# A change to a kernel

A Trainium2 kernel in raw Bass. Each change is traced through the code before it is run; then its result is given, and at the end why.

## The inputs

The reference program's inputs, by name, type and shape:

~~~text
x: float32 [4, 512, 512]
ctx_2048: float32 [4, 512, 512]
g_xattn: float32 [2]
g_ffn: float32 [2]
L0_xattn_w: float32 [512]
L0_xattn_u: float32 [512]
L0_ffn_w1: float32 [2048, 512]
L0_ffn_w2: float32 [2048, 512]
L0_ffn_w3: float32 [512, 2048]
L1_xattn_wq: float32 [512, 512]
L1_xattn_bq: float32 [512]
L1_xattn_wkv: float32 [1024, 512]
L1_xattn_bkv: float32 [1024]
L1_xattn_wp: float32 [512, 512]
L1_xattn_bp: float32 [512]
L1_ffn_gamma: float32 [512]
L1_ffn_W: float32 [512, 512]
~~~

## The kernel

This version passes the check below. Parts that the changes do not touch are left out, as marked.

~~~python
from contextlib import ExitStack
import concourse.bass as bass
# ... lines 3 to 8 stand in the diff
P = 128
BATCH, SEQ, D = 4, 512, 512
TOK = BATCH * SEQ // P
TB = SEQ // P
DB = D // P
FF = 2048
FB = FF // P
# ... lines 16 to 18 left out
HEADS, DH = 16, 32
HG = P // DH
SCALE = DH ** -0.5
RND = 12582912.0
XUP = 1024.0
WUP = 256.0
LN_EPS = 1e-5
def up_to(eng, sem, value):
    if isinstance(value, int) and value <= 0:
        return
    eng.wait_ge(sem, value)
class Chain:
    def __init__(self, eng, sem):
        self.eng, self.sem, self.base, self.n = eng, sem, 0, 0
    def link(self, ins):
        ins.then_inc(self.sem, 1)
        self.n += 1
        self.eng.wait_ge(self.sem, self.base + self.n)
    def turn(self, per_turn, k):
        self.before, self.per_turn = self.base + self.n, per_turn
        self.base, self.n = self.before + per_turn * k, 0
    def turns_over(self, turns):
        assert self.n == self.per_turn, (self.n, self.per_turn)
        self.base, self.n = self.before + turns * self.per_turn, 0
def flamingo_kernel(nc, x, ctx_2048, g_xattn, g_ffn, w, u, w1, w2, w3, wq, bq, wkv, bkv, wp, bp, gamma, wl, out):
    stack = ExitStack()
    with stack:
        def sb(name, shape, dt):
            return stack.enter_context(nc.sbuf_tensor(name, shape, dt))
        def sem(name):
            return stack.enter_context(nc.semaphore(name))
        x_rows = x.rearrange("b (t p) d -> p (b t) d", p=P)
        out_rows = out.rearrange("b (t p) d -> p (b t) d", p=P)
        ctx_rows = ctx_2048.rearrange("b (t p) d -> b p t d", p=P)
# ... lines 53 to 58 left out
        X = sb("X", [P, TOK, D], F32)
        WQT = sb("WQT", [P, DB, D], F16)
        WPT = sb("WPT", [P, DB, D], F16)
        WLT = sb("WLT", [P, DB, D], F16)
        id32 = sb("id32", [P, P], F32)
        id16 = sb("id16", [P, P], F16)
        ones = sb("ones", [P, P], F32)
        bv_all = sb("bv_all", [P, D], F32)
        bp_all = sb("bp_all", [P, D], F32)
        gam_all = sb("gam_all", [P, D], F32)
        swp_all = sb("swp_all", [P, D], F32)
        vec = sb("vec", [P, 64], F32)
# ... lines 71 to 92 stand in the diff
        W3T = A[:, 16384:24576].rearrange("p (k c) -> p k c", k=FB)
        wkv_raw = A[:, 0:8192].bitcast(F32)
        wkv_hi, wkv_lo = A[:, 8192:12288], A[:, 12288:16384]
# ... lines 96 to 98 left out
        B = sb("B", [P, NB], F16)
        used = [0]
        def part(count, dt, pat=None, **kw):
            n16 = count * (2 if dt == F32 else 1)
            a = B[:, used[0]:used[0] + n16]
            used[0] += n16
            assert used[0] <= NB, used[0]
            if dt == F32:
                a = a.bitcast(F32)
            return a.rearrange(pat, **kw) if pat else a
        WKVH = part(DB * 2 * D, F16, "p (k c) -> p k c", k=DB)
        WKVL = part(DB * 2 * D, F16, "p (k c) -> p k c", k=DB)
        CTX = part(TB * D, F32, "p (t d) -> p t d", t=TB)
        XN = part(TB * D, F32, "p (t d) -> p t d", t=TB)
        VT = part(DB * SEQ, F32, "p (k s) -> p k s", k=DB)
        CH = part(DB * SEQ, F16, "p (k s) -> p k s", k=DB)
        CL = part(DB * SEQ, F16, "p (k s) -> p k s", k=DB)
# ... lines 116 to 125 stand in the diff
        VO = [part(512, F32) for _ in range(2)]
        ints = [XN[:, 0:2, :].rearrange("p t d -> p (t d)").bitcast(F16).rearrange("p (k d) -> p k d", k=DB),
                XN[:, 2:4, :].rearrange("p t d -> p (t d)").bitcast(F16).rearrange("p (k d) -> p k d", k=DB),
                CH]
        wl_raw = VT
# ... lines 131 to 144 left out
        PR = [A[:, 16384 + 1024 * n:16384 + 1024 * (n + 1)].bitcast(F32) for n in range(8)]
        QALL = part(2 * DB * TOK * P, F16, "p (h k s) -> p h k s", h=2, k=DB)
        LX, LI = part(D, F32), part(D, F16)
        LT = part(D, F16, "p (k t) -> p k t", k=DB)
        SXB, DIAG = part(P, F32), part(P, F32)
        QF, QB = part(D, F32, "p (k t) -> p k t", k=DB), part(D, F32, "p (k t) -> p k t", k=DB)
        QM, QSC, QR = part(4, F32), part(4, F32), part(4, F32)
        VB = part(TB * D, F32, "p (t d) -> p t d", t=TB)
        NMX = part(16, F32, "p (t j) -> p t j", t=TB)
        NHL = part(32, F16, "p (t h j) -> p t h j", t=TB, h=2)
        CT = part(512, F16)
        OT, SM = part(512, F32), part(512, F32)
        RDEN = part(16, F32)
        sc3 = part(64, F32, "p (n t) -> p n t", t=TB)
        FV, FR, ZM, ZAM, ZR, ZSC = (sc3[:, n, 0:2] for n in range(6))
        OM, OSC, OR, OST = (part(TOK, F32) for _ in range(4))
# ... lines 161 to 166 left out
        OIT = part(2 * D, F16, "p (n t) -> p n t", t=P)
        RO = part(2 * D, F32, "p (t d) -> p t d", t=2)
        Z = part(2 * D, F32, "p (t d) -> p t d", t=2)
        ZI = part(2 * D, F16, "p (t d) -> p t d", t=2)
        ZT = part(2 * D, F16, "p (n t) -> p n t", t=P)
        k_dram = nc.dram_tensor("k_parts", (BATCH, 2, D, SEQ), F16, kind="Internal").ap()
# ... lines 173 to 178 stand in the diff
        piece_in = [sem("piece_in0"), sem("piece_in1")]
        dve_step, act_step, pool_step = sem("dve_step"), sem("act_step"), sem("pool_step")
        vec_ps = sem("vec_ps")
        vec_dve, vec_act = sem("vec_dve"), sem("vec_act")
        stats_ready, rstd_ready = sem("stats_ready"), sem("rstd_ready")
        wkv_hi_done, wkv_lo_done, ints_done = sem("wkv_hi_done"), sem("wkv_lo_done"), sem("ints_done")
# ... lines 185 to 194 stand in the diff
        st2, rstd2, xhl = sem("st2"), sem("rstd2"), sem("xhl")
        pxn_done, xt_done, xu_done, lx_done = sem("pxn_done"), sem("xt_done"), sem("xu_done"), sem("lx_done")
# ... lines 197 to 231 left out
        def batches(eng, turn_):
            turn_(0, True, False)
            with eng.Fori(1, BATCH - 1) as b:
                turn_(b, False, False)
            turn_(BATCH - 1, False, True)
        def there(u):
            return not isinstance(u, int) or u >= 0
        def following(b, g):
            return (b, g + 1) if g < DB - 1 else (b + 1, 0)
        def x_turned(eng, k, a):
            eng.wait_ge(xT_in[a], (k + 1) * 16)
        def preceding(b, g):
            return (b, g - 1) if g else (b - 1, DB - 1)
        block = stack.enter_context(nc.Block())
        @block.sync
        def _(sp):
            for to, frm in ((vrows[0:4, :], by_block(w)), (vrows[4:8, :], by_block(u)), (vrows[8:12, :], by_block(bq)),
# ... lines 249 to 252 left out
                sp.dma_start(to, frm).then_inc(small_in, 16)
            sp.dma_start(wkv_raw.rearrange("p (k d) -> p k d", d=D), tiled(wkv)).then_inc(wkv_in, 16)
            sp.dma_start(X[:, 0:TB, :], x_rows[:, 0:TB, :]).then_inc(x_in[0], 16)
            sp.dma_start(CTX, ctx_rows[0]).then_inc(ctx_in, 16)
            sp.dma_start(wq_raw, tiled(wq)).then_inc(wqp_in, 16)
            sp.dma_start(wp_raw, tiled(wp)).then_inc(wqp_in, 16)
# ... lines 259 to 298 stand in the diff
            def turn_x(i, a):
                sp.wait_ge(xhi, i + 1)
# ... lines 301 to 351 left out
            def store(s, live):
                if live(s - LAG):
                    u = s - LAG
                    sp.wait_ge(z_added, u + 1)
                    sp.dma_start(out_rows[:, bass.ds(u * 2, 2), :], X[:, bass.ds(u * 2, 2), :]).then_inc(out_done, 16)
# ... lines 357 to 359 left out
        def _(pool):
            step = Chain(pool, pool_step)
            for t in (id32, id16):
                step.link(nc.gpsimd.memset(t[:, :], 0.0))
                nc.gpsimd.affine_select(out=t[:, :], in_=t[:, :], compare_op=ALU.not_equal, fill=1.0, base=0,
                                        pattern=[[-1, P]], channel_multiplier=1).then_inc(consts_set, 1)
            nc.gpsimd.memset(ones[:, :], 1.0).then_inc(consts_set, 1)
            nc.gpsimd.memset(eps[:, 0:4], LN_EPS)
# ... lines 368 to 382 stand in the diff
                pool.wait_ge(ctx_hi, s + 1)
                pool.wait_ge(ctx_vt, s + 1)
# ... lines 385 to 412 stand in the diff
                        up_to(pool, k_out[k % 2], 16 * (2 * b + k // 2))
                    else:
# ... lines 415 to 430 stand in the diff
                step.link(nc.gpsimd.tensor_tensor(rs1[:, 0:1], rs1[:, 0:1], half[:, 0:1], ALU.pow))
                step.link(nc.gpsimd.tensor_tensor(nm1[:, 0:1], mv1[:, 0, 0:1], rs1[:, 0:1], ALU.mult))
                nc.gpsimd.tensor_tensor(sh1[:, 0:1], held[:, 1:2], nm1[:, 0:1], ALU.subtract).then_inc(rstd2, 1)
            def prep_lo(i):
                pool.wait_ge(xhl, i + 1)
                pool.wait_ge(xhi, i + 1)
                nc.gpsimd.tensor_tensor(PHL[:, 1, :], PD, PHL[:, 0, :], ALU.subtract).then_inc(xlo, 1)
            def lo_part(i, j):
# ... lines 439 to 442 left out
                nc.gpsimd.tensor_tensor(HLb[j][:, 1, :], Db[j % 2], HLb[j][:, 0, :], ALU.subtract).then_inc(lo_done, 1)
            def q_rstd(u):
# ... lines 445 to 448 left out
                nc.gpsimd.tensor_tensor(sh1[:, 1:2], held[:, 1:2], nm1[:, 1:2], ALU.subtract).then_inc(rstd3, 1)
# ... lines 450 to 453 left out
            def x_bias(u):
                pool.wait_ge(qs3, u + 1)
                rows = X[:, bass.ds(u, 1), :].rearrange("p a d -> p (a d)")
                nc.gpsimd.tensor_tensor(rows, rows, bp_all[:, :], ALU.add).then_inc(x_biased, 1)
            def q_low(u):
                pool.wait_ge(q_hi, u + 1)
                nc.gpsimd.tensor_tensor(held[:, 0:1], held[:, 1:2], held[:, 1:2], ALU.add)
                cols = bass.ds(u * P, P)
# ... lines 462 to 504 left out
            def add_weights(b, first, last):
                for g in range(DB):
                    n = b * DB + g
                    for t in (1, 2):
                        for j in range(HG):
# ... lines 510 to 514 left out
                            nc.gpsimd.tensor_tensor(ACC[j], PR[j] if t == 1 else ACC[j], PR[(HG * t + j) % 8],
                                                    ALU.add).then_inc(acc_done, 1)
            batches(pool, add_weights)
            def out_step(s, live):
# ... lines 519 to 521 left out
                if live(s - 1):
# ... lines 523 to 528 left out
                    rows = X[:, bass.ds(u * 2, 2), :]
                    nc.gpsimd.tensor_tensor(rows, rows, RO, ALU.add).then_inc(x3_ready, 1)
            pipeline(pool, out_step)
        @block.scalar
        def _(act):
            step = Chain(act, act_step)
# ... lines 535 to 542 stand in the diff
                act.wait_ge(small_turned, g + 1)
                nc.scalar.copy(turned_rows(g), bank_rows(g)).then_inc(small_out_act, 1)
            act.wait_ge(swp_ps, 1)
            nc.scalar.copy(swp_all[:, :], bank[7][:, :]).then_inc(small_out_act, 1)
            act.wait_ge(vec_act, 2)
            act.wait_ge(consts_set, 4)
            def high_context(b):
                for k in range(DB):
                    act.wait_ge(vT_ps, b * DB + k + 1)
                    if k == 0:
# ... lines 553 to 596 stand in the diff
                                         scale=1.0 / WUP).then_inc(key_f, 1)
                    act.wait_ge(key_f, s + 1)
                    if isinstance(b, int):
                        up_to(act, k_out[k % 2], 16 * (2 * b + k // 2))
# ... lines 601 to 608 stand in the diff
                    for n in range(3):
                        ins = nc.scalar.activation(JUNK, wst[k % 2][:, n, :], ACT.Abs,
                                                   accum_out=absw[:, n, bass.ds(s, 1)])
                        if n < 2:
                            step.link(ins)
# ... lines 614 to 629 stand in the diff
                act.wait_ge(rstd2, i + 1)
                up_to(act, xt_done, i)
                nc.scalar.activation(PXN, row(i), ACT.Identity, bias=sh1[:, 0:1], scale=rs1[:, 0:1]).then_inc(pxn_done, 1)
            def prep_round(i):
                act.wait_ge(xt_done, i + 1)
                nc.scalar.activation(PT, PT, ACT.Copy, bias=RND).then_inc(xu_done, 1)
            def prep_hi(i):
                act.wait_ge(xhl, i + 1)
                nc.scalar.copy(PHL[:, 0, :], PD).then_inc(xhi, 1)
            def silu(c, q):
                act.wait_ge(a_ps, c + 1)
                up_to(act, h_done, c - 1)
                nc.scalar.activation(SAb[q], bank[q][:, :], ACT.Silu, scale=SA).then_inc(silu_done, 1)
            def round_up(c, q):
                act.wait_ge(t_done, c + 1)
                nc.scalar.activation(Tb[q], Tb[q], ACT.Copy, bias=RND).then_inc(u_done, 1)
            def high(i, j):
                act.wait_ge(d_done, FC * i + j + 1)
                up_to(act, hT_in[j], i * 16)
                nc.scalar.copy(HLb[j][:, 0, :], Db[j % 2]).then_inc(hi_done, 1)
# ... lines 650 to 662 left out
            def q_bias(u):
                act.wait_ge(qf_ready, u + 1)
                up_to(act, q_lo, u)
                for k in range(DB):
                    last_ = nc.scalar.activation(QB[:, k, :], QF[:, k, :], ACT.Identity, bias=BQ[:, k:k + 1],
                                                 scale=SWQP[:, k:k + 1])
# ... lines 669 to 712 left out
            q_norm(TOK - 1)
            q_bias(TOK - 2)
# ... lines 715 to 720 stand in the diff
                act.wait_ge(c_ps, n + 1)
                up_to(act, c_in, n * 32)
                nc.scalar.copy(CT[0:8, :], bank16[4][0:8, 0:512]).then_inc(ct_ready, 1)
            def ot_out(b, g):
# ... lines 725 to 727 left out
                nc.scalar.copy(OT, bank[6][:, :]).then_inc(ot_ready, 1)
            def attend(b, first, last):
                for g in range(DB):
                    n = b * DB + g
                    for t in range(TB):
# ... lines 733 to 735 left out
                        for j in range(HG):
# ... lines 737 to 743 left out
                            nc.scalar.activation(PR[(HG * t + j) % 8], bank[2 + j % 2][:, :], ACT.Exp,
                                                 scale=SCALE).then_inc(exp_done, 1)
# ... lines 746 to 748 left out
            def out_step(s, live):
# ... lines 750 to 754 left out
                if live(s - 1):
                    act.wait_ge(w_ps, s)
                    up_to(act, x3_ready, s - 1)
                    for t in range(2):
                        last = nc.scalar.activation(RO[:, t, :], bank[t][:, :], ACT.Copy,
                                                    scale=OST[:, bass.ds((s - 1) * 2 + t, 1)])
# ... lines 761 to 777 left out
        def _(pe):
            mm, turn = nc.tensor.matmul, nc.tensor.transpose
# ... lines 780 to 782 left out
            for g, (src, _, n) in enumerate(T_GROUPS):
# ... lines 784 to 789 left out
                if g >= 4:
                    pe.wait_ge(small_out_act if g % 2 == 0 else small_out_dve, (g - 4) // 2 + 1)
                if g == 12:
                    pass
                rows = src.rearrange("p (t k d) -> p t k d", k=DB, d=P)
# ... lines 795 to 799 left out
                if g == 7:
                    pe.wait_ge(wl_sum, 1)
                    pe.wait_ge(vec_dve, 1)
                    mm(bank[6][:, 0:1], ones[:, :], PART[:, 3:4], start=True, stop=True).then_inc(wl_mean_ps, 1)
            pe.wait_ge(swp_diag, 1)
            mm(bank[7][:, :], ones[:, :], T32[:, 2, :], start=True, stop=True).then_inc(swp_ps, 1)
            pe.wait_ge(small_out_act, 8)
            pe.wait_ge(small_out_dve, 7)
            def key_turn(b, k):
# ... lines 809 to 817 stand in the diff
                    pe.wait_ge(ctx_in, 16 * (b + 1))
                else:
                    pe.wait_ge(ctx_in, (b + 1) * 16)
                for k in range(DB):
# ... lines 822 to 827 stand in the diff
            def y_turn(s):
# ... lines 829 to 835 stand in the diff
            def mix(b, first, last):
                for k in range(DB):
                    s = b * DB + k
                    if not (last and k == DB - 1):
# ... lines 840 to 845 stand in the diff
                    for p, j in parts:
                        if k == 0 and p == 2 and j == 0:
                            pe.wait_ge(ctx_lo, DB * b + DB)
                        wt, cx = operands[p]
                        last_ = mm(bank[6][:, :], wt[:, j, k * P:k * P + P], cx[:, j, :],
                                   start=(p == 0 and j == 0), stop=(p == 2 and j == DB - 1))
                    last_.then_inc(key_ps, 1)
                    if k > 0:
                        y_turn(s - 1)
                    up_to(pe, val_sb, s)
                    for p, j in parts:
                        wt, cx = operands[p]
                        last_ = mm(bank[7][:, :], cx[:, j, k * P:k * P + P], wt[:, j, D:2 * D],
                                   start=(p == 0 and j == 0), stop=(p == 2 and j == DB - 1))
# ... lines 860 to 874 stand in the diff
            pe.wait_ge(means_in, 1)
            mm(bank[7][:, 0:3], ones[:, :], PART[:, 0:3], start=True, stop=True).then_inc(means_ps, 1)
# ... lines 877 to 905 left out
            def q_project(u):
                pe.wait_ge(lt_out, u + 1)
                up_to(pe, qf_ready, u)
                for k in range(DB):
                    for j in range(DB):
                        last_ = mm(bank[7][:, k * P:k * P + P], WQT[:, j, k * P:k * P + P], LT[:, j, :],
# ... lines 912 to 939 left out
            def rows(b, g, n):
# ... lines 941 to 947 left out
            def c_turn(b, g):
# ... lines 949 to 951 left out
                for t in range(TB):
                    last_ = turn(bank16[4][0:8, t * P:t * P + P], NHL[:, t, :, :].rearrange("p h j -> p (h j)"), id16[:, :])
# ... lines 954 to 961 left out
            def weigh(b, g, t):
# ... lines 963 to 966 left out
                for j in range(HG):
                    last_ = mm(bank[6][DH * j:DH * j + DH, :], VB[:, t, (HG * g + j) * DH:(HG * g + j + 1) * DH],
# ... lines 969 to 979 left out
            def o_turn(b, g):
# ... lines 981 to 983 left out
                for t in range(TB):
                    last_ = turn(bank[5][:, t * P:t * P + P], OT[:, t * P:t * P + P], id32[:, :])
                last_.then_inc(o_ps, 1)
            def sum_turn(b, g, final=False):
# ... lines 988 to 990 left out
                for t in range(TB):
                    last_ = turn(bank[4][:, t * P:t * P + P], SM[:, t * P:t * P + P], id32[:, :])
# ... lines 993 to 1035 left out
            def turn_pair(to, src, done):
                for t in range(2):
                    for k in range(DB):
                        last_ = turn(to[:, (DB * t + k) * P:(DB * t + k + 1) * P], src[:, t, k * P:k * P + P], id16[:, :])
                last_.then_inc(done, 1)
            def project(first_bank, src, wt, done):
                for t in range(2):
                    for k in range(DB):
                        last_ = mm(bank[first_bank + t][:, :], src[:, DB * t + k, :], wt[:, k, :],
# ... lines 1045 to 1066 left out
        def _(dve):
            step = Chain(dve, dve_step)
            link = step.link
            ts, tt, stt = nc.vector.tensor_scalar, nc.vector.tensor_tensor, nc.vector.scalar_tensor_tensor
            reduce, recip = nc.vector.tensor_reduce, nc.vector.reciprocal
            dve.wait_ge(small_in, 16 * NSMALL)
            dve.wait_ge(vec_ps, 1)
            link(nc.vector.tensor_copy(vec[:, 0:16], bank[6][:, 0:16]))
            link(ts(NWP, W_, 0.0, -1.0, ALU.max, ALU.mult))
# ... lines 1076 to 1082 stand in the diff
            stt(wkv_lo, wkv_raw, WUP, wkv_hi, ALU.mult, ALU.subtract).then_inc(wkv_lo_done, 1)
            for b in range(1):
                dve.wait_ge(x_in[b], 16)
                for t in range(TB):
                    last = nc.vector.bn_stats(st[:, TB * b + t, :], X[:, TB * b + t, :])
# ... lines 1088 to 1091 left out
            def small_out(g):
                dve.wait_ge(small_turned, g + 1)
                nc.vector.tensor_copy(turned_rows(g), bank_rows(g)).then_inc(small_out_dve, 1)
# ... lines 1095 to 1114 left out
            ts(ints[2], wl_raw, 1.0, None, ALU.min).then_inc(ints_done, 1)
            dve.wait_ge(consts_set, 4)
# ... lines 1117 to 1120 left out
            for b in range(1, BATCH):
# ... lines 1122 to 1125 left out
                for t in range(TB):
                    last = nc.vector.bn_aggr(mv[:, TB * b + t, :], st[:, TB * b + t, :])
                last.then_inc(stats_ready, 1)
            small_out(9)
            small_out(11)
# ... lines 1131 to 1176 stand in the diff
            reduce(PART[:, 0:3], absw[:, :, :], AX.X, ALU.add).then_inc(means_in, 1)
            dve.wait_ge(means_ps, 1)
            link(ts(MEAN[:, 0:3], bank[7][:, 0:3], 1.0 / (FF * D), 1e-30, ALU.mult, ALU.max))
            link(tt(C3, MEAN[:, 0:1], MEAN[:, 1:2], ALU.mult))
            link(ts(TMPS, C3, 8.0, None, ALU.mult))
            link(recip(EPSH, TMPS))
# ... lines 1183 to 1185 left out
            link(ts(TMPS, MEAN[:, 0:1], 8.0 * XUP, None, ALU.mult))
            link(recip(C2, TMPS))
            link(ts(SA, MEAN[:, 0:1], 1.0 / XUP, None, ALU.mult))
            dve.wait_ge(mixed, 4 * BATCH)
            dve.wait_ge(key_lo, 4 * BATCH)
# ... lines 1191 to 1197 stand in the diff
            grouped = lambda a: a.rearrange("p (g e) -> p g e", g=NG)
            spread = lambda n: gsm[:, n, :].rearrange("p (g e) -> p g e", e=1).to_broadcast([P, NG, GS])
            def prep_stats(i):
                nc.vector.memset(held[:, 3:4], 0.0)
                link(nc.vector.bn_stats(st1[:, 0, :], X[:, bass.ds(i, 1), :].rearrange("p a d -> p (a d)")))
                nc.vector.memset(held[:, 2:3], 0.0)
                nc.vector.bn_aggr(mv1[:, 0, :], st1[:, 0, :]).then_inc(st2, 1)
            def prep_max(i):
# ... lines 1206 to 1210 left out
                tt(grouped(PT), grouped(PXN), spread(6), ALU.mult).then_inc(xt_done, 1)
            def prep_scaled(i):
                dve.wait_ge(xu_done, i + 1)
                up_to(dve, xlo, i)
                stt(grouped(PD), grouped(PT), RND, spread(7), ALU.subtract, ALU.mult).then_inc(xhl, 1)
            def hidden(c, q):
                dve.wait_ge(b_ps, c + 1)
                dve.wait_ge(silu_done, c + 1)
                stt(Hb[q], bank[2 + q][:, :], C2, SAb[q], ALU.mult, ALU.mult).then_inc(h_done, 1)
# ... lines 1220 to 1228 left out
            def residual(i, q):
# ... lines 1230 to 1233 left out
                rows = X[:, bass.ds(i, 1), :].rearrange("p a d -> p (a d)")
# ... lines 1235 to 1452 left out
~~~

## The check

Each version is built for the chip and then run in the instruction-level simulator with its race detector on. The run must end, and the outputs must be finite and agree with the reference within bounds. A version can fail by a data race, a semaphore race, a deadlock, NaN or inf, wrong values, a read of memory that it has not written, or a refusal by the build. The simulator fills memory that was never written with NaN and refuses most reads of bytes that still belong to an earlier tile.

## Change 1, to the kernel above

~~~diff
--- before.py
+++ after.py
@@ -3,6 +3,7 @@
 from concourse import mybir
 F32 = mybir.dt.float32
 F16 = mybir.dt.float16
+BF16 = mybir.dt.bfloat16
 ALU = mybir.AluOpType
 ACT = mybir.ActivationFunctionType
 AX = mybir.AxisListType
@@ -71,22 +72,22 @@
         W_, U_, BQ, BK = vec[:, 0:4], vec[:, 4:8], vec[:, 8:12], vec[:, 12:16]
         TG = vec[:, 16:20]
         NWP, UP = vec[:, 20:24], vec[:, 24:28]
-        DEC, US, UM = vec[:, 28:32], vec[:, 32:36], vec[:, 36:40]
+        DEC, US, LUM = vec[:, 28:32], vec[:, 32:36], vec[:, 36:40]
         ABSM, SWQP, RWQP = vec[:, 40:48], vec[:, 48:56], vec[:, 56:64]
         vrows = sb("vrows", [4 * DB, P], F32)
         ffs = sb("ffs", [P, 16], F32)
         PART, MEAN = ffs[:, 0:4], ffs[:, 4:8]
-        SA, C2, EPSH, C3, WS, LSC, TMPS = (ffs[:, n:n + 1] for n in range(8, 15))
+        SA, C2, EPSH, C3, WS, LSC, TMPS, NTG = (ffs[:, n:n + 1] for n in range(8, 16))
         absw = sb("absw", [P, 3, TOK], F32)
         st = sb("st", [P, TOK, 6], F32)
         mv = sb("mv", [P, TOK, 2], F32)
         rs = sb("rs", [P, TOK], F32)
-        shift = sb("shift", [P, TOK], F32)
         eps = sb("eps", [P, 8], F32)
         held = sb("held", [P, 4], F32)
         st1, mv1, rs1 = sb("st1", [P, TB, 6], F32), sb("mv1", [P, TB, 2], F32), sb("rs1", [P, TB], F32)
         sh1, nm1 = sb("sh1", [P, TB], F32), sb("nm1", [P, TB], F32)
         half = sb("half", [P, TOK], F32)
+        WG, WREST = sb("WG", [DB, 3, P], BF16), sb("WREST", [DB, P], F32)
         A = sb("A", [P, 24576], F16)
         W1T = A[:, 0:8192].rearrange("p (k f) -> p k f", k=DB)
         W2T = A[:, 8192:16384].rearrange("p (k f) -> p k f", k=DB)
@@ -116,10 +117,9 @@
         wst = [part(3 * 512, F32, "p (w d) -> p w d", w=3) for _ in range(2)]
         wsg = part(3 * 512, F16, "p (w d) -> p w d", w=3)
         T32 = part(10 * 512, F32, "p (n s) -> p n s", n=10)
-        E = [T32[:, 0, :], T32[:, 1, :]]
-        ER, FT, EV, SUMW, SUMV, IOTA, UE0, UEV = (T32[:, n, :] for n in range(2, 10))
-        UE = [UE0, part(512, F32)]
-        YT = part(512, F32)
+        UE, UEV = [T32[:, 0, :], T32[:, 1, :]], [T32[:, 2, :], T32[:, 3, :]]
+        YT, INV, Y0, IOTA = T32[:, 4, :], T32[:, 5, :], T32[:, 6, :], T32[:, 7, :]
+        GROW = T32[0:DB, 8:10, :].bitcast(F16).rearrange("p n (h s) -> p (n h) s", h=2)
         JUNK = part(512, F32)
         KF = part(512, F32)
         KHL = [part(2 * 512, F16, "p (h s) -> p h s", h=2) for _ in range(2)]
@@ -173,6 +173,7 @@
         v_dram = nc.dram_tensor("v_rows", (BATCH, SEQ, D), F32, kind="Internal").ap()
         bank = [stack.enter_context(nc.psum_tensor(f"bank{n}", [P, 512], F32)) for n in range(8)]
         bank16 = [t[:, :].bitcast(F16) for t in bank]
+        NUM, DEN, E = bank[3], bank[4], bank[5]
         consts_set, small_in, wkv_in, wqp_in, wl_in = sem("consts_set"), sem("small_in"), sem("wkv_in"), sem("wqp_in"), sem("wl_in")
         x_in = [sem(f"x_in{b}") for b in range(BATCH)]
         ctx_in = sem("ctx_in")
@@ -185,10 +186,12 @@
         wl_sum, wl_mean_ps, swp_diag, swp_ps = sem("wl_sum"), sem("wl_mean_ps"), sem("swp_diag"), sem("swp_ps")
         small_turned, small_out_act, small_out_dve = sem("small_turned"), sem("small_out_act"), sem("small_out_dve")
         vT_ps, ctx_hi, ctx_vt, ctx_lo = sem("vT_ps"), sem("ctx_hi"), sem("ctx_vt"), sem("ctx_lo")
-        xn_ready, kT_ps, exp_k, exp_f, e_ready = sem("xn_ready"), sem("kT_ps"), sem("exp_k"), sem("exp_f"), sem("e_ready")
+        xn_ready, kT_ps, e_ready, grow_set, grow_w = sem("xn_ready"), sem("kT_ps"), sem("e_ready"), sem("grow_set"), sem("grow_w")
         ev_ready, ue_ready, uev_ready, scans_done = sem("ev_ready"), sem("ue_ready"), sem("uev_ready"), sem("scans_done")
-        ratio_ready, y_ready, yT_ps, mixed = sem("ratio_ready"), sem("y_ready"), sem("yT_ps"), sem("mixed")
-        signs, abs_done, wT_ps, wT_out = sem("signs"), sem("abs_done"), sem("wT_ps"), sem("wT_out")
+        sums_done, den_set, num_set = sem("sums_done"), sem("den_set"), sem("num_set")
+        logs_done, inv_ready, trial_done, first_done = sem("logs_done"), sem("inv_ready"), sem("trial_done"), sem("first_done")
+        y_ready, yT_ps, mixed = sem("y_ready"), sem("yT_ps"), sem("mixed")
+        signs, abs_done, wT_in = sem("signs"), sem("abs_done"), sem("wT_in")
         key_ps, key_f, key_hi, key_lo, val_ps, val_sb = sem("key_ps"), sem("key_f"), sem("key_hi"), sem("key_lo"), sem("val_ps"), sem("val_sb")
         k_out, v_out = [sem("k_out0"), sem("k_out1")], [sem("v_out0"), sem("v_out1")]
         means_in, means_ps, ff_scales = sem("means_in"), sem("means_ps"), sem("ff_scales")
@@ -259,40 +262,36 @@
             sp.dma_start(wl_raw, tiled(wl)).then_inc(wl_in, 16)
             for b in range(1, BATCH):
                 sp.dma_start(X[:, TB * b:TB * b + TB, :], x_rows[:, TB * b:TB * b + TB, :]).then_inc(x_in[b], 16)
-            def pieces(b, k):
-                s = b * DB + k
-                if isinstance(s, int):
-                    up_to(sp, signs, s - 1)
-                    up_to(sp, abs_done, s - 1)
-                else:
-                    sp.wait_ge(signs, s - 1)
-                    sp.wait_ge(abs_done, s - 1)
-                dst = wst[k % 2]
+            def pieces(s):
+                up_to(sp, signs, s - 1)
+                up_to(sp, abs_done, s - 1)
+                b, k = divmod(s, DB)
                 for n, frm in enumerate((w1_rows[s], w2_rows[s], w3_rows[b][:, k * 512:k * 512 + 512])):
-                    sp.dma_start(dst[:, n, :], frm).then_inc(piece_in[k % 2], 16)
-            def stores(b, k):
-                s = b * DB + k
-                up_to(sp, key_hi, s + 1)
-                up_to(sp, key_lo, s + 1)
+                    sp.dma_start(wst[k % 2][:, n, :], frm).then_inc(piece_in[k % 2], 16)
+            def turn_weights(s):
+                sp.wait_ge(signs, s + 1)
+                b, k = divmod(s, DB)
+                for n, to in enumerate((W1T[:, :, s * P:s * P + P], W2T[:, :, s * P:s * P + P],
+                                        W3T[:, DB * k:DB * k + DB, b * P:b * P + P])):
+                    sp.dma_start_transpose(to, wsg[:, n, :]).then_inc(wT_in, 16)
+            def stores(s):
+                b, k = divmod(s, DB)
+                sp.wait_ge(key_hi, s + 1)
+                sp.wait_ge(key_lo, s + 1)
                 sp.dma_start(k_dram[b].rearrange("h (k p) s -> k p h s", p=P)[k], KHL[k % 2]).then_inc(k_out[k % 2], 16)
-                up_to(sp, val_sb, s + 1)
+                sp.wait_ge(val_sb, s + 1)
                 sp.dma_start(v_dram[b].rearrange("(t p) d -> t p d", p=P)[k], VO[k % 2]).then_inc(v_out[k % 2], 16)
-            def mix(b, last):
-                pieces(b, 0)
-                pieces(b, 1)
-                if not last:
-                    sp.wait_ge(vT_ps, DB * b + DB)
-                    sp.dma_start(CTX, ctx_rows[b + 1]).then_inc(ctx_in, 16)
-                stores(b, 0)
-                pieces(b, 2)
-                stores(b, 1)
-                pieces(b, 3)
-                stores(b, 2)
-                stores(b, 3)
-            mix(0, False)
-            with sp.Fori(1, BATCH - 1) as b:
-                mix(b, False)
-            mix(BATCH - 1, True)
+            pieces(0)
+            for s in range(DB * BATCH):
+                if s + 1 < DB * BATCH:
+                    pieces(s + 1)
+                if s % DB == 0 and s // DB + 1 < BATCH:
+                    sp.wait_ge(vT_ps, s + DB)
+                    sp.dma_start(CTX, ctx_rows[s // DB + 1]).then_inc(ctx_in, 16)
+                if s > 0:
+                    stores(s - 1)
+                turn_weights(s)
+            stores(DB * BATCH - 1)
             for p in range(2):
                 sp.wait_ge(k_out[p], 16 * 8)
                 sp.wait_ge(v_out[p], 16 * 8)
@@ -368,15 +367,17 @@
             nc.gpsimd.memset(eps[:, 4:8], 1e-6)
             nc.gpsimd.memset(held[:, :], 0.0)
             step.link(nc.gpsimd.memset(half[:, :], -0.5))
-            nc.gpsimd.iota(IOTA, pattern=[[1, SEQ]], base=0, channel_multiplier=0,
-                           allow_small_or_imprecise_dtypes=True).then_inc(consts_set, 1)
+            step.link(nc.gpsimd.iota(IOTA, pattern=[[1, SEQ]], base=0, channel_multiplier=0,
+                                     allow_small_or_imprecise_dtypes=True))
+            for k in range(DB):
+                nc.gpsimd.affine_select(out=GROW[:, k, :], in_=IOTA[0:DB, :], compare_op=ALU.is_equal, fill=0.0, base=-k,
+                                        pattern=[[0, SEQ]], channel_multiplier=1).then_inc(grow_set, 1)
+            nc.gpsimd.memset(held[:, :], 0.0).then_inc(consts_set, 1)
             for b in range(BATCH):
                 cols = slice(TB * b, TB * b + TB)
                 pool.wait_ge(stats_ready, b + 1)
                 step.link(nc.gpsimd.tensor_scalar(rs[:, cols], mv[:, cols, 1], 1.0, LN_EPS, ALU.mult, ALU.add))
                 step.link(nc.gpsimd.tensor_tensor(rs[:, cols], rs[:, cols], half[:, cols], ALU.pow))
-                step.link(nc.gpsimd.tensor_tensor(shift[:, cols], mv[:, cols, 0], rs[:, cols], ALU.mult))
-                nc.gpsimd.tensor_scalar(shift[:, cols], shift[:, cols], -1.0, 0.0, ALU.mult, ALU.add).then_inc(rstd_ready, 1)
             pool.wait_ge(vec_act, 2)
             def low_context(b, k):
                 s = b * DB + k
@@ -385,28 +386,29 @@
                 if k == 0:
                     up_to(pool, val_ps, DB * b)
                 nc.gpsimd.tensor_tensor(CL[:, k, :], VT[:, k, :], CH[:, k, :], ALU.subtract).then_inc(ctx_lo, 1)
-            def weights(b, k):
+            def numerators(b, k):
                 s = b * DB + k
-                pool.wait_ge(exp_k, s + 1)
-                pool.wait_ge(exp_f, s + 1)
-                up_to(pool, scans_done, s - 1)
-                up_to(pool, ue_ready, s)
-                nc.gpsimd.tensor_tensor(E[k % 2], ER, FT, ALU.mult).then_inc(e_ready, 1)
-                pool.wait_ge(e_ready, s + 1)
-                up_to(pool, y_ready, s - 1)
-                nc.gpsimd.tensor_tensor(UE[k % 2], E[k % 2], UM[:, k:k + 1].to_broadcast([P, SEQ]),
-                                        ALU.mult).then_inc(ue_ready, 1)
+                pool.wait_ge(ctx_vt, s + 1)
+                pool.wait_ge(ue_ready, s + 1)
+                up_to(pool, num_set, s - 1)
+                nc.gpsimd.tensor_tensor(UEV[k % 2], UE[k % 2], VT[:, k, :], ALU.mult).then_inc(uev_ready, 1)
+            def normed(b):
+                up_to(pool, kT_ps, DB * b)
+                for t in range(TB):
+                    i = b * TB + t
+                    last_ = nc.gpsimd.tensor_scalar(XN[:, t, :], X[:, bass.ds(i, 1), :].rearrange("p a d -> p (a d)"),
+                                                    mv[:, bass.ds(i, 1), 0], rs[:, bass.ds(i, 1)], ALU.subtract, ALU.mult)
+                last_.then_inc(xn_ready, 1)
             def mix(b, first, last):
                 for k in range(DB):
                     s = b * DB + k
-                    pool.wait_ge(ev_ready, s + 1)
-                    up_to(pool, y_ready, s)
-                    nc.gpsimd.tensor_tensor(UEV, EV, UM[:, k:k + 1].to_broadcast([P, SEQ]), ALU.mult).then_inc(uev_ready, 1)
+                    if k < DB - 1:
+                        numerators(b, k + 1)
                     if k == 0:
                         low_context(b, 2)
                         low_context(b, 3)
-                    if not (last and k == DB - 1):
-                        weights(*following(b, k))
+                    if k == 2 and not last:
+                        normed(b + 1)
                     pool.wait_ge(key_f, s + 1)
                     pool.wait_ge(key_hi, s + 1)
                     if isinstance(b, int):
@@ -415,16 +417,18 @@
                         pool.wait_ge(k_out[k % 2], (2 * b + k // 2) * 16)
                     nc.gpsimd.tensor_tensor(KHL[k % 2][:, 1, :], KF, KHL[k % 2][:, 0, :],
                                             ALU.subtract).then_inc(key_lo, 1)
-                    pool.wait_ge(ratio_ready, s + 1)
-                    up_to(pool, yT_ps, s)
-                    nc.gpsimd.tensor_tensor(YT, UEV, UE[k % 2], ALU.mult).then_inc(y_ready, 1)
                     if k == DB - 1 and not last:
                         low_context(b + 1, 0)
+                        numerators(b + 1, 0)
                         low_context(b + 1, 1)
+            pool.wait_ge(small_out_dve, 7)
+            pool.wait_ge(small_out_act, 7)
+            normed(0)
+            numerators(0, 0)
             low_context(0, 0)
             low_context(0, 1)
-            weights(0, 0)
-            batches(pool, mix)
+            for b in range(BATCH):
+                mix(b, b == 0, b == BATCH - 1)
             def prep(i):
                 pool.wait_ge(st2, i + 1)
                 step.link(nc.gpsimd.tensor_tensor(rs1[:, 0:1], mv1[:, 0, 1:2], eps[:, 0:1], ALU.add))
@@ -535,8 +539,9 @@
             act.wait_ge(wkv_in, 16)
             nc.scalar.activation(wkv_hi, wkv_raw, ACT.Copy, scale=WUP).then_inc(wkv_hi_done, 1)
             act.wait_ge(vec_dve, 1)
-            nc.scalar.activation(vec[:, 28:40], vec[:, 28:40], ACT.Exp).then_inc(vec_act, 1)
+            nc.scalar.activation(vec[:, 28:36], vec[:, 28:36], ACT.Exp).then_inc(vec_act, 1)
             nc.scalar.activation(TG, TG, ACT.Tanh).then_inc(vec_act, 1)
+            nc.scalar.preload_act_table_set("natural_log_exp_and_others")
             act.wait_ge(wl_in, 16)
             nc.scalar.activation(T32[:, 2:6, :], wl_raw, ACT.Abs, accum_out=PART[:, 3:4]).then_inc(wl_sum, 1)
             for g in range(0, len(T_GROUPS), 2):
@@ -553,44 +558,43 @@
                         up_to(act, val_ps, DB * b)
                     nc.scalar.copy(CH[:, k, :], bank[1 + k % 2][:, :]).then_inc(ctx_hi, 1)
                     if k == 0:
-                        up_to(act, ratio_ready, DB * b)
+                        up_to(act, num_set, DB * b)
                         up_to(act, ctx_lo, DB * b)
                     nc.scalar.copy(VT[:, k, :], bank[1 + k % 2][:, :]).then_inc(ctx_vt, 1)
-            def normed(b):
-                act.wait_ge(rstd_ready, BATCH)
-                up_to(act, kT_ps, DB * b)
-                for t in range(TB):
-                    i = b * TB + t
-                    last_ = nc.scalar.activation(XN[:, t, :], X[:, bass.ds(i, 1), :].rearrange("p a d -> p (a d)"),
-                                                 ACT.Identity, bias=shift[:, bass.ds(i, 1)], scale=rs[:, bass.ds(i, 1)])
-                last_.then_inc(xn_ready, 1)
-            def exponentials(b, k):
+            def first_weights(b, k):
                 s = b * DB + k
                 act.wait_ge(kT_ps, s + 1)
-                up_to(act, e_ready, s)
-                nc.scalar.activation(ER, bank[0][:, :], ACT.Exp).then_inc(exp_k, 1)
-                nc.scalar.activation(FT, IOTA, ACT.Exp, scale=NWP[:, k:k + 1]).then_inc(exp_f, 1)
-            def weights_out(b, k):
+                up_to(act, den_set, s - 1)
+                up_to(act, uev_ready, s - 1)
+                nc.scalar.activation(UE[k % 2], bank[0][:, :], ACT.Exp, bias=LUM[:, k:k + 1]).then_inc(ue_ready, 1)
+            def weights(b, k):
                 s = b * DB + k
-                act.wait_ge(wT_ps, s + 1)
-                rows = bass.ds(s * P, P)
-                nc.scalar.copy(W1T[:, :, rows], bank16[4][:, 0:512].rearrange("p (k r) -> p k r", k=DB))
-                nc.scalar.copy(W2T[:, :, rows], bank16[4][:, 512:1024].rearrange("p (k r) -> p k r", k=DB))
-                nc.scalar.copy(W3T[:, DB * k:DB * k + DB, bass.ds(b * P, P)],
-                               bank16[5][:, 0:512].rearrange("p (k r) -> p k r", k=DB)).then_inc(wT_out, 1)
+                up_to(act, sums_done, s)
+                up_to(act, ev_ready, s)
+                nc.scalar.activation(E[:, :], bank[0][:, :], ACT.Exp).then_inc(e_ready, 1)
+            def inverse(b, k):
+                s = b * DB + k
+                act.wait_ge(den_set, s + 1)
+                up_to(act, trial_done, s)
+                up_to(act, first_done, s)
+                nc.scalar.activation(INV, DEN[:, :], ACT.Ln).then_inc(logs_done, 1)
+                act.wait_ge(logs_done, s + 1)
+                nc.scalar.activation(INV, INV, ACT.Exp, scale=-1.0).then_inc(inv_ready, 1)
             def mix(b, first, last):
                 for k in range(DB):
                     s = b * DB + k
-                    if not (last and k == DB - 1):
-                        exponentials(*following(b, k))
                     if isinstance(b, int):
                         up_to(act, piece_in[k % 2], 48 * (2 * b + k // 2 + 1))
+                        up_to(act, wT_in, 48 * s)
                     else:
                         act.wait_ge(piece_in[k % 2], (2 * b + k // 2 + 1) * 48)
-                    up_to(act, wT_ps, s)
+                        act.wait_ge(wT_in, (b * DB + k) * 48)
                     nc.scalar.activation(wsg, wst[k % 2], ACT.Sign).then_inc(signs, 1)
-                    if not (first and k == 0):
-                        weights_out(*preceding(b, k))
+                    if not (last and k == DB - 1):
+                        first_weights(*following(b, k))
+                    inverse(b, k)
+                    if not (last and k == DB - 1):
+                        weights(*following(b, k))
                     act.wait_ge(key_ps, s + 1)
                     up_to(act, key_lo, s)
                     nc.scalar.activation(KF, bank[6][:, :], ACT.Identity, bias=BK[:, k:k + 1],
@@ -601,8 +605,6 @@
                     else:
                         act.wait_ge(k_out[k % 2], (2 * b + k // 2) * 16)
                     nc.scalar.copy(KHL[k % 2][:, 0, :], KF).then_inc(key_hi, 1)
-                    if k == 2 and not last:
-                        normed(b + 1)
                     if k == DB - 1 and not last:
                         high_context(b + 1)
                     up_to(act, abs_done, s)
@@ -614,16 +616,16 @@
                         else:
                             ins.then_inc(abs_done, 1)
             act.wait_ge(small_out_dve, 7)
-            normed(0)
             high_context(0)
-            exponentials(0, 0)
+            first_weights(0, 0)
+            weights(0, 0)
             mix(0, True, False)
             with act.Fori(1, BATCH - 1) as b:
                 step.turn(2 * DB, b - 1)
                 mix(b, False, False)
             step.turns_over(BATCH - 2)
             mix(BATCH - 1, False, True)
-            weights_out(BATCH - 1, DB - 1)
+            nc.scalar.preload_act_table(ACT.Silu)
             act.wait_ge(ff_scales, 1)
             row = lambda i: X[:, bass.ds(i, 1), :].rearrange("p a d -> p (a d)")
             def prep_norm(i):
@@ -715,6 +717,7 @@
             q_round(TOK - 1)
             q_operands(TOK - 1)
             q_bias(TOK - 1)
+            nc.scalar.preload_act_table(ACT.Exp)
             act.wait_ge(area_free, 1)
             def c_out(b, g):
                 n = b * DB + g
@@ -809,9 +812,13 @@
                 s = b * DB + k
                 if k == 0:
                     pe.wait_ge(xn_ready, b + 1)
-                up_to(pe, exp_k, s)
+                up_to(pe, ue_ready, s)
+                up_to(pe, e_ready, s)
+                for n in range(3):
+                    mm(bank[0][:, :], WG[:, n, :], GROW[:, k, :], start=(n == 0), stop=False)
                 for t in range(TB):
-                    last_ = turn(bank[0][:, t * P:t * P + P], XN[:, t, k * P:k * P + P], id32[:, :])
+                    last_ = mm(bank[0][:, t * P:t * P + P], XN[:, t, k * P:k * P + P], id32[:, :],
+                               start=False, stop=(t == TB - 1))
                 last_.then_inc(kT_ps, 1)
             def context_turn(b):
                 if isinstance(b, int):
@@ -822,6 +829,8 @@
                     s = b * DB + k
                     up_to(pe, ctx_hi, s - 1)
                     up_to(pe, ctx_vt, s - 1)
+                    if k == 1:
+                        up_to(pe, mixed, DB * b - 1)
                     for t in range(TB):
                         last_ = turn(bank[1 + k % 2][:, t * P:t * P + P], CTX[:, t, k * P:k * P + P], id32[:, :])
                     last_.then_inc(vT_ps, 1)
@@ -829,7 +838,7 @@
                 pe.wait_ge(y_ready, s + 1)
                 up_to(pe, mixed, s)
                 for t in range(TB):
-                    last_ = turn(bank[3][:, t * P:t * P + P], YT[:, t * P:t * P + P], id32[:, :])
+                    last_ = turn(bank[2][:, t * P:t * P + P], YT[:, t * P:t * P + P], id32[:, :])
                 last_.then_inc(yT_ps, 1)
             parts = [(p, j) for p in range(3) for j in range(DB)]
             operands = ((WKVH, CH), (WKVL, CH), (WKVH, CL))
@@ -840,6 +849,7 @@
                         key_turn(*following(b, k))
                     if k == 0:
                         up_to(pe, ctx_hi, DB * b + DB)
+                        up_to(pe, ctx_vt, DB * b + DB)
                     if k == 0 and not first:
                         y_turn(s - 1)
                     up_to(pe, key_f, s)
@@ -860,15 +870,9 @@
                     last_.then_inc(val_ps, 1)
                     if k == DB - 1 and not last:
                         context_turn(b + 1)
-                    pe.wait_ge(signs, s + 1)
-                    up_to(pe, wT_out, s)
-                    for n in range(3):
-                        for j in range(DB):
-                            q = DB * n + j
-                            last_ = turn(bank16[4 + q // 8][:, q % 8 * P:q % 8 * P + P], wsg[:, n, j * P:j * P + P],
-                                         id16[:, :])
-                    last_.then_inc(wT_ps, 1)
             context_turn(0)
+            pe.wait_ge(grow_set, DB)
+            pe.wait_ge(grow_w, 1)
             key_turn(0, 0)
             batches(pe, mix)
             y_turn(DB * BATCH - 1)
@@ -1076,7 +1080,14 @@
             link(tt(UP, U_, NWP, ALU.subtract))
             ts(DEC, W_, 0.0, None, ALU.min)
             ts(US, UP, 0.0, -1.0, ALU.max, ALU.mult)
-            ts(UM, UP, 0.0, None, ALU.min).then_inc(vec_dve, 1)
+            ts(LUM, UP, 0.0, None, ALU.min).then_inc(vec_dve, 1)
+            link(ts(WREST[:, :], vrows[0:DB, :], 0.0, -1.0, ALU.max, ALU.mult))
+            for n in range(3):
+                last = nc.vector.tensor_copy(WG[:, n, :], WREST[:, :])
+                if n < 2:
+                    link(last)
+                    link(tt(WREST[:, :], WREST[:, :], WG[:, n, :], ALU.subtract))
+            last.then_inc(grow_w, 1)
             def stats(i):
                 nc.vector.bn_stats(st[:, bass.ds(i, 1), :], X[:, bass.ds(i, 1), :])
             dve.wait_ge(wkv_hi_done, 1)
@@ -1131,46 +1142,62 @@
             small_out(13)
             dve.wait_ge(small_out_act, 8)
             dve.wait_ge(vec_act, 2)
-            dve.wait_ge(rstd_ready, BATCH)
+            link(ts(NTG, TG[:, 0:1], -1.0, None, ALU.mult))
             def residual(b, k):
                 dve.wait_ge(yT_ps, b * DB + k + 1)
                 rows = X[:, bass.ds(b * TB, TB), k * P:k * P + P]
-                stt(rows, bank[3][:, :].rearrange("p (t c) -> p t c", t=TB), TG[:, 0:1], rows,
+                stt(rows, bank[2][:, :].rearrange("p (t c) -> p t c", t=TB), NTG, rows,
                     ALU.mult, ALU.add).then_inc(mixed, 1)
+            def ratio(b, k):
+                s = b * DB + k
+                dve.wait_ge(inv_ready, s + 1)
+                tt(DEN[:, :], DEN[:, :], INV, ALU.mult).then_inc(trial_done, 1)
+                dve.wait_ge(num_set, s + 1)
+                tt(Y0, NUM[:, :], INV, ALU.mult).then_inc(first_done, 1)
+                dve.wait_ge(trial_done, s + 1)
+                dve.wait_ge(first_done, s + 1)
+                up_to(dve, yT_ps, s)
+                stt(YT[:, 0:1], DEN[:, SEQ - 1:SEQ], 2.0, Y0[:, SEQ - 1:SEQ], ALU.subtract, ALU.mult)
+                stt(YT[:, 1:SEQ], DEN[:, 0:SEQ - 1], 2.0, Y0[:, 0:SEQ - 1], ALU.subtract, ALU.mult).then_inc(y_ready, 1)
+            def values(b, k):
+                dve.wait_ge(val_ps, b * DB + k + 1)
+                if isinstance(b, int):
+                    up_to(dve, v_out[k % 2], 16 * (2 * b + k // 2))
+                else:
+                    dve.wait_ge(v_out[k % 2], (2 * b + k // 2) * 16)
+                stt(VO[k % 2], bank[7][:, :], 1.0 / WUP, bv_all[:, :], ALU.mult, ALU.add).then_inc(val_sb, 1)
             def mix(b, first, last):
                 for k in range(DB):
                     s = b * DB + k
+                    if not (first and k == 0):
+                        ratio(*preceding(b, k))
+                    dve.wait_ge(e_ready, s + 1)
+                    up_to(dve, y_ready, s)
+                    nc.vector.tensor_tensor_scan(DEN[:, :], DEC[:, k:k + 1].to_broadcast([P, SEQ]), E[:, :], 0.0,
+                                                 ALU.mult, ALU.add).then_inc(sums_done, 1)
                     dve.wait_ge(ctx_vt, s + 1)
-                    dve.wait_ge(e_ready, s + 1)
-                    up_to(dve, uev_ready, s)
-                    tt(EV, E[k % 2], VT[:, k, :], ALU.mult).then_inc(ev_ready, 1)
-                    nc.vector.tensor_tensor_scan(SUMW, DEC[:, k:k + 1].to_broadcast([P, SEQ]), E[k % 2], 0.0,
-                                                 ALU.mult, ALU.add)
+                    tt(NUM[:, :], E[:, :], VT[:, k, :], ALU.mult).then_inc(ev_ready, 1)
+                    dve.wait_ge(sums_done, s + 1)
+                    dve.wait_ge(ue_ready, s + 1)
+                    stt(DEN[:, 0:SEQ - 1], DEN[:, 0:SEQ - 1], US[:, k:k + 1], UE[k % 2][:, 1:SEQ], ALU.mult, ALU.add)
+                    nc.vector.memset(DEN[:, SEQ - 1:SEQ], 1.0).then_inc(den_set, 1)
                     dve.wait_ge(ev_ready, s + 1)
-                    nc.vector.tensor_tensor_scan(SUMV, DEC[:, k:k + 1].to_broadcast([P, SEQ]), EV, 0.0,
+                    nc.vector.tensor_tensor_scan(NUM[:, :], DEC[:, k:k + 1].to_broadcast([P, SEQ]), NUM[:, :], 0.0,
                                                  ALU.mult, ALU.add).then_inc(scans_done, 1)
+                    if not (first and k == 0):
+                        values(*preceding(b, k))
                     dve.wait_ge(scans_done, s + 1)
-                    dve.wait_ge(ue_ready, s + 1)
-                    stt(UE[k % 2][:, 1:SEQ], SUMW[:, 0:SEQ - 1], US[:, k:k + 1], UE[k % 2][:, 1:SEQ], ALU.mult, ALU.add)
                     dve.wait_ge(uev_ready, s + 1)
-                    stt(UEV[:, 1:SEQ], SUMV[:, 0:SEQ - 1], US[:, k:k + 1], UEV[:, 1:SEQ], ALU.mult, ALU.add)
-                    nc.vector.memset(UE[k % 2][:, 0:1], 1.0)
-                    link(nc.vector.tensor_copy(UEV[:, 0:1], VT[:, k, 0:1]))
-                    recip(UE[k % 2], UE[k % 2]).then_inc(ratio_ready, 1)
+                    stt(NUM[:, 0:SEQ - 1], NUM[:, 0:SEQ - 1], US[:, k:k + 1], UEV[k % 2][:, 1:SEQ], ALU.mult, ALU.add)
+                    nc.vector.tensor_copy(NUM[:, SEQ - 1:SEQ], VT[:, k, 0:1]).then_inc(num_set, 1)
                     if not (first and k == 0):
                         residual(*preceding(b, k))
-                    dve.wait_ge(val_ps, s + 1)
-                    if isinstance(b, int):
-                        up_to(dve, v_out[k % 2], 16 * (2 * b + k // 2))
-                    else:
-                        dve.wait_ge(v_out[k % 2], (2 * b + k // 2) * 16)
-                    stt(VO[k % 2], bank[7][:, :], 1.0 / WUP, bv_all[:, :], ALU.mult, ALU.add).then_inc(val_sb, 1)
             mix(0, True, False)
             with dve.Fori(1, BATCH - 1) as b:
-                step.turn(DB, b - 1)
                 mix(b, False, False)
-            step.turns_over(BATCH - 2)
             mix(BATCH - 1, False, True)
+            values(BATCH - 1, DB - 1)
+            ratio(BATCH - 1, DB - 1)
             residual(BATCH - 1, DB - 1)
             link(tt(bp_all[:, :], bp_all[:, :], TG[:, 1:2].to_broadcast([P, D]), ALU.mult))
             dve.wait_ge(abs_done, DB * BATCH)
@@ -1191,7 +1218,7 @@
             for n in range(2):
                 dve.wait_ge(k_out[n], 16 * 8)
                 dve.wait_ge(v_out[n], 16 * 8)
-            dve.wait_ge(wT_out, 4 * BATCH)
+            dve.wait_ge(wT_in, 48 * DB * BATCH)
             link(ts(TMPS, MEAN[:, 0:1], 1.0, None, ALU.mult))
             ts(TMPS, MEAN[:, 0:1], 1.0, None, ALU.mult).then_inc(ff_scales, 1)
             dve.wait_ge(ff_scales, 1)
~~~

### Trace

1. Hunks in order.
   - Header: BF16 added. LUM takes UM's columns 36:40. NTG is `ffs` column 15. `shift` goes; WG and WREST come.
   - T32 is re-cut: UE in slots 0-1, UEV in 2-3, YT 4, INV 5, Y0 6, IOTA 7, GROW on partitions 0-3 of 8-9.
   - PSUM: NUM, DEN and E become banks 3, 4 and 5. yT moves to bank 2.
   - SP: the loop is unrolled, and weight turning becomes `dma_start_transpose` on `wT_in`.
   - Pool: builds GROW, takes over `normed`, and makes UEV by multiplying UE by VT.
   - ACT: both exponentials read bank 0; `inverse` does Ln then Exp.
   - PE: `key_turn` becomes an accumulation group; the weight turns go.
   - DVE: builds WG; `ratio`, `values` and the scans are reordered.

2. Space. UE's second half and YT lose their own parts of B, 4 KiB per partition in all, and now lie in T32, still inside B; `shift` leaves. WG and WREST add 768 + 512 bytes. B itself keeps its `NB` columns whatever its parts use, so the total rises by about 1.2 KiB per partition, to about 204 KiB, which still fits in about 208 KiB.

3. Is the growth term correctly built? `WREST = max(w,0)*-1` is read from `vrows[0:DB]`, after `small_in`. Each WG piece is copied, linked, subtracted and linked, and `grow_w` rises on the third copy. GROW row p of block k keeps IOTA where `-k + p` is 0 and holds 0 elsewhere, so it is fully written. Integers to 511 are exact in F16. The three matmuls give NWP[k,p]*s. PE waits `grow_set` 4 and `grow_w` 1 before the first. IOTA is linked before the selects read it.

4. Does `consts_set` still reach 4? Two selects, `ones` and the final `held` memset give 4, as before.

5. Accumulation in bank 0. The first WG matmul has start over all 512 columns. The next two and the four XN pieces have start=False. The Trainium skill says such a matmul adds where the bit is set, and PSUM writes of matmuls land in issue order. Only the last piece has stop; the skill says `last_mm` has no effect. Operands are 16-bit with 16-bit, then fp32 with fp32. Bank 0 is rewritten only after `ue_ready` s and `e_ready` s, both ACT readers.

6. Vector operands. The Trainium skill allows one PSUM tensor input per VectorE instruction. `tt(DEN, DEN, INV)`, `tt(Y0, NUM, INV)`, the product of E and VT, and each `stt` have exactly one. The scans have DEC from SBUF and one from PSUM. All outputs into PSUM are fp32. GpSimd touches only X, XN, UE, UEV, VT, CH and CL, all SBUF.

7. Arithmetic. UE = exp(k + LUM) equals the old E*UM; the in-place Exp covers columns 28:36 only, so LUM stays a logarithm. DEN column c holds the sum for token c+1, and column 511 is set to 1 with NUM = VT[:,k,0]. `YT[:,0:1]` takes column 511 and the rest take 0..510. YT = (DEN*INV - 2)*NUM*INV is minus the refined quotient, and `residual` multiplies by NTG = -TG. Signs agree.

8. First trips, looked at for deadlock. Pool: `normed(0)` gives `xn_ready` 1, then `numerators(0,0)` waits `ctx_vt` 1 and `ue_ready` 1. ACT does `high_context(0)` first, with vT_ps from PE `context_turn(0)`, which needs nothing of Pool. Then kT 1 gives `ue_ready` 1 and `e_ready` 1. PE k=0 turns key 1. ACT writes UE[1], then `inverse(0,0)` waits `den_set` 1, which DVE reaches from `e_ready` 1. Pool's `numerators(0,1)` needs `ue_ready` 2, already available, so low contexts 2 and 3 follow and `ctx_lo` reaches 4. DVE trip 1 runs `ratio(0,0)`, scans, then `values(0,0)` on `val_ps` 1. No circle.

9. Batch boundary, b=0, k=3. `first_weights(1,0)` waits kT 5, which needs `xn_ready` 2. Pool issues `normed(1)` at k=2, on kT 4, before waiting `key_f` 3. PE's `context_turn(1)` at its k=1 waits `mixed` 3, from `residual(0,2)` in DVE trip 3, whose needs are `val_ps` 3, `uev_ready` 4 and yT 3, all earlier. ACT `high_context(1)` waits `num_set` 4, reached without the new context. `y_turn(3)` then writes bank 2 only after `ctx_hi` 8 and `ctx_vt` 8.

10. Do the new PSUM banks collide? DEN is read by ACT's Ln after `den_set` s+1; DVE next touches bank 4 in `ratio`, after `inv_ready`. Between those DVE works on banks 3, 7 and 2. E is rewritten after `sums_done` s and `ev_ready` s, its two readers. NUM belongs to DVE alone. Bank 2's yT write waits `mixed` s. Setup uses of these banks end under `small_out_act` 8 and `small_out_dve` 7.

11. Overwrites in SBUF. UE waits `den_set` s-1 and `uev_ready` s-1, its two readers of two trips ago. UEV waits `num_set` s-1. INV waits `trial_done` and `first_done` s. YT waits yT s. VT waits `num_set` 4b and `ctx_lo` 4b; `num_set` follows every DVE read and the Pool product. XN aliases ints[0] and ints[1]; Pool waits both small_out counts of 7, the fourteen groups, before `normed(0)`. UEV's slots 2-3 were the Abs output and the diagonal; `ue_ready` follows ACT's `swp_ps` wait. Whether left-out setup lines use slots 8-9 is not visible.

12. Weight transposes. wsg is F16, 128 rows, the target is SBUF and the issuer is SP alone, which matches the Trainium skill's conditions for a DMA transpose. Three DMAs add 48. `Sign` of s waits 48*s, and SP issues group s after `signs` s+1, so no two groups share the count. W1T and W2T lie over wkv_hi/lo; `signs` 1 comes after ACT's `small_out_dve` 7. DVE's final wait is 48*16 = 768.

13. SP progress. At s=1, `pieces(2)` waits signs 1 and abs 1, `stores(0)` waits `val_sb` 1 from DVE trip 1, and `turn_weights(1)` waits signs 2. ACT trip 2 needs wT 96, after that. At s=15 the last `stores` waits `val_sb` 16, from the trailing `values`.

14. Counters. DVE `mix` has no link left and its `turn` calls go. ACT keeps two links per k, so `2 * DB` = 8 holds. `values(b-1, 3)` waits `v_out[1]` at 16 for the first batch: store s=1. `rstd_ready` has lost both setters and waiters.

15. Forecast. No fault emerges. The riskiest access is DEN shared between ACT's Ln and DVE in bank 4, closed by `den_set`, `inv_ready` and the `y_ready` wait before the next scan. What remains is build acceptance of the three-dimensional transpose target and the mixed 16-bit matmul. A pass is expected.

Verdict before the run: it passes the check (chance of passing: 75 in 100).

### Result

The version passed the check. It also gave the right result on a Trainium2 chip.

## Why change 1 passed

A near version failed with a data race:

~~~text
RaceCondition: Single-core race (core 0)
WRITE(B) without proper synchronization with prior op READ(B) which is PE instruction #67, but this WRITE is only synchronized with PE instructions through #66.
Prior Instruction I-4589 :  PE Matmult wait:S[small_out_act]>=3 out=[dt.float16@bank0_set:[[1024, 128], [1, 128]]] in=[dt.float16@id16_set:[[128, 128], [1, 128]], dt.float16@B_set+12288:[[51200, 128], [1, 128]]] start_tensor_calc=True stop_tensor_calc=True is_transpose=True tile_size=(128, 128) tile_position=(0, 0) 
[cut]
~~~

From that version to this one:

~~~diff
--- before.py
+++ after.py
@@ -422,4 +422,6 @@
                         numerators(b + 1, 0)
                         low_context(b + 1, 1)
+            pool.wait_ge(small_out_dve, 7)
+            pool.wait_ge(small_out_act, 7)
             normed(0)
             numerators(0, 0)
@@ -1171,4 +1173,5 @@
                         ratio(*preceding(b, k))
                     dve.wait_ge(e_ready, s + 1)
+                    up_to(dve, y_ready, s)
                     nc.vector.tensor_tensor_scan(DEN[:, :], DEC[:, k:k + 1].to_broadcast([P, SEQ]), E[:, :], 0.0,
                                                  ALU.mult, ALU.add).then_inc(sums_done, 1)
~~~

The likeliest place to break was `normed(0)` after its move from ACT to Pool. It writes XN, and `ints[0]` and `ints[1]` are views of XN that PE transposes during setup. On ACT the write was protected: ACT makes the even-numbered group copies itself, in order, and had `act.wait_ge(small_out_dve, 7)` before `normed(0)`. On Pool only `stats_ready` and `vec_act` precede it, and neither follows those transposes.

The near version lacked `pool.wait_ge(small_out_dve, 7)` and `pool.wait_ge(small_out_act, 7)`. It also lacked `up_to(dve, y_ready, s)` before the DEN scan; that line orders DVE's write of bank 4 behind DVE's own reads and cannot bear on this message, which is about `B` and PE. Its message names a PE transpose reading `B_set+12288` with `id16`. WKVH, WKVL and CTX take 4096 F16 columns each, so 12288 is the first column of XN, that is `ints[0]`. Its wait `small_out_act>=3` is group 8, since (8-4)//2+1 = 3. The message as printed does not name the writer. Of the lines that differ, only the two Pool waits can put a write into `B` behind PE, and the Pool write behind them that covers column 12288 is the `tensor_scalar` into `XN[:, t, :]`.

The two waits cover seven copies on ACT and seven on DVE. Each copy follows its group's transposes, so both reads of the ints views are over. The deciding rule comes from the message: a write must be synchronised with the prior read.

The trace in hindsight. Step 11 decided it: XN aliases `ints[0]` and `ints[1]`, and Pool waits both counts of 7 before `normed(0)`. Step 15 ranked DEN in bank 4 as riskiest instead; the `y_ready` wait it cites is the third line that the near version lacked, but the printed message does not report on it.

False, step 12: "W1T and W2T lie over wkv_hi/lo". W2T, columns 8192:16384, covers both; W1T, 0:8192, lies over `wkv_raw`. The ordering it drew still holds. Also false, step 6: GpSimd does not touch "only" the listed buffers, since it also reads KF, `mv` and `rs` and reads and writes KHL; these are in SBUF too, so its conclusion stands.

The pass settles step 15's two doubts, the transpose target and the mixed 16-bit matmul, on the build and on the chip. Step 11's slots 8-9 and step 10's setup banks rested partly on left-out lines.

To carry over. When a write into an aliased buffer moves to another engine, list what the old engine's own earlier work and waits ordered before it, and check that the new engine waits for each reader of the old view.
